# A change to a kernel

A Trainium2 kernel in raw Bass. Each change is traced through the code before it is run; then its result is given, and at the end why.

## The inputs

From the reference program:

~~~python
kernel_name = 'mk_seq_preln_d1_jaxref_r8_d4a0fb'
~~~

The reference program's inputs, by name, type and shape:

~~~text
L0_attn_x: float32 [2, 1024, 128]
L0_attn_Wq: float32 [512, 128]
L0_attn_Wk: float32 [512, 128]
L0_attn_Wv: float32 [1024, 128]
L0_attn_Wg: float32 [1024, 128]
L0_attn_Wo: float32 [128, 1024]
L0_attn_gn_weight: float32 [1024]
L0_attn_gn_bias: float32 [1024]
L0_ffn_centroids: float32 [8, 128]
L0_ffn_ln_g: float32 [8, 128]
L0_ffn_ln_b: float32 [8, 128]
L0_ffn_W1: float32 [8, 128, 512]
L0_ffn_b1: float32 [8, 512]
L0_ffn_W2: float32 [8, 512, 128]
L0_ffn_b2: float32 [8, 128]
~~~

## The kernel

This version passes the check below. Parts that the changes do not touch are left out, as marked.

~~~python
from contextlib import ExitStack
import numpy as np
import concourse.bass as bass
from concourse import mybir
F32 = mybir.dt.float32
F32R = mybir.dt.float32r
I32 = mybir.dt.int32
U32 = mybir.dt.uint32
ALU = mybir.AluOpType
ACT = mybir.ActivationFunctionType
AX = mybir.AxisListType
ds = bass.ds
P = 128
B, T, HID = 2, 1024, 128
H, D, V = 8, 64, 128
NC = T // P
HP = H // 2
E, F = 8, 512
FC = F // P
EPS = 1e-5
NTOK = B * T
NT = NTOK // P
SLOTS = NT + E - 1
SLOTW = SLOTS + 1
QT = NT
RING = 4
LEAD = RING + 1
LAG = LEAD + 1
_at = 0
def _col(n):
    global _at
    _at += n
    return slice(_at - n, _at)
C_ID = _col(P)
C_COS = _col(NC * D)
C_SIN = _col(NC * D)
C_GV = _col(H)
C_EPS = _col(H)
C_GCV = _col(HP * V)
C_MASK = _col(H * P)
C_PART = _col(1)
C_PAD = _col(1)
C_TRI = _col(P)
C_IOTA = _col(P)
C_SLOT = _col(SLOTW)
C_FIRST = _col(E)
C_STEP = _col(NT)
C_TOK = _col(NT)
C_ONES = _col(P)
C_ALL = _at
def constants():
# ... lines 52 to 56 left out
    cos = np.concatenate([np.cos(ang), np.cos(ang)], 1)
    sin = np.concatenate([-np.sin(ang), np.sin(ang)], 1)
    c[:, C_COS] = cos.reshape(NC, P, D).transpose(1, 0, 2).reshape(P, -1)
    c[:, C_SIN] = sin.reshape(NC, P, D).transpose(1, 0, 2).reshape(P, -1)
    gamma = 1.0 - 2.0 ** (-5.0 - np.arange(H, dtype=np.float64))
    c[:, C_GV] = gamma[None, :] ** (P - i)[:, None]
    c[:, C_EPS] = D * EPS * gamma[None, :] ** (-2.0 * i)[:, None]
    for half in range(2):
        c[half * D:(half + 1) * D, C_GCV] = np.repeat(gamma[half::2] ** P, V)
    causal = (i[None, :] >= i[:, None]).astype(np.float64)
    order = [2 * p + half for half in range(2) for p in range(HP)]
    c[:, C_MASK] = (causal[:, None, :] * gamma[order][None, :, None] ** -i[:, None, None].astype(np.float64)).reshape(P, -1)
    c[:, C_TRI] = i[:, None] < i[None, :]
    c[:, C_IOTA] = i
    c[:, C_PART] = i[:, None]
# ... lines 72 to 79 left out
def preln_retention_moe_kernel(nc, x_in, wqkvg_in, wo_in, gn_in, cen_in, lng_in, lnb_in,
                               w1_in, b1_in, w2_in, b2_in, const_in, out):
    ctx = ExitStack()
    with ctx:
        def sb(name, shape, dt=F32):
            return ctx.enter_context(nc.sbuf_tensor(name, shape, dt))
        def sem(name):
            return ctx.enter_context(nc.semaphore(name))
        payload = nc.dram_tensor("payload", (NTOK, 2 * HID), F32, kind="Internal").ap()
        cst = sb("cst", [P, C_ALL])
# ... lines 90 to 102 left out
        xn = sb("xn", [P, B, HID])
        xT_hi = sb("xT_hi", [P, B, P], F32R)
        xT_lo = sb("xT_lo", [P, B, P], F32R)
        rot = sb("rot", [P, 4, 512])
        rot_sin = sb("rot_sin", [P, 2, 512])
        kg = sb("kg", [P, B, 512])
        v_sb = sb("v_sb", [P, B, H * V])
        qkT = sb("qkT", [P, 4, 512])
        prob = sb("prob", [P, B, 2, 512])
        state = sb("state", [P, B, HP * V])
# ... lines 113 to 130 left out
        ve_u, rs_u, mean_u, nb_u = [small[:, 158 + 16 * k:174 + 16 * k].rearrange("p (b h) -> p b h", b=B) for k in range(4)]
        tmp_u = [small[:, 222 + 8 * k:230 + 8 * k] for k in range(3)]
        bankA, bankB, bankC, bankD = [ctx.enter_context(nc.psum_tensor(f"bank{c}", [P, 512], F32)) for c in "ABCD"]
        ring = [bankA, bankD, bankB, bankC]
        bankU = [[ctx.enter_context(nc.psum_tensor(f"bankU{b}{par}", [P, 512], F32)) for par in range(2)] for b in range(B)]
        route = sb("route", [P, 128])
        best, first, rank, tile_f, row_f = [route[:, 2 * k:2 * k + 2] for k in range(5)]
        eq, chosen, before, placed = [route[:, 16 + 16 * k:32 + 16 * k].rearrange("p (b e) -> p b e", b=B) for k in range(4)]
# ... lines 139 to 150 left out
        table = sb("table", [P, SLOTW + LAG, 2], U32)
# ... lines 152 to 157 left out
        resid = sgf[:, 1536:2048].rearrange("p (r n) -> p r n", r=RING)
        exT = sgf[:, 2048:2048 + 2 * P].rearrange("p (a t) -> p a t", a=2)
        hidT = sgf[:, 2560:3584].rearrange("p (a c t) -> p a c t", a=2, c=FC)
        w1_cur = sb("w1_cur", [P, 2, F])
        w2_cur = sb("w2_cur", [P, RING, F])
        b1_cur = sb("b1_cur", [P, RING, FC])
        ident = cst[:, C_ID]
        cos_t = cst[:, C_COS].rearrange("p (n d) -> p n d", d=D)
        sin_t = cst[:, C_SIN].rearrange("p (n d) -> p n d", d=D)
        mask_t = cst[:, C_MASK].rearrange("p (a n) -> p a n", a=2)
        x_in_sem = [sem(f"x_in_sem{i}") for i in range(2)]
        id_in = sem("id_in")
        c_in = [sem(f"c_in{i}") for i in range(2)]
        w_in = [sem(f"w_in{i}") for i in range(3)]
        small_in = sem("small_in")
        wo_in_sem = sem("wo_in_sem")
# ... lines 174 to 181 left out
        qk_mm, rot_mul, rot_add = sem("qk_mm"), sem("rot_mul"), sem("rot_add")
        v_mm, v_done = sem("v_mm"), sem("v_done")
        qkT_mm, qkT_done = sem("qkT_mm"), sem("qkT_done")
        sc_mm, sc_done = sem("sc_mm"), sem("sc_done")
        u_mm, u_var, u_rstd, z_done = sem("u_mm"), sem("u_var"), sem("u_rstd"), sem("z_done")
        kg_done, decayed, st_mm, st_done = sem("kg_done"), sem("decayed"), sem("st_mm"), sem("st_done")
        zT_mm, za_done, y_done, y_dve = sem("zT_mm"), sem("za_done"), sem("y_done"), sem("y_dve")
        wo_mm, x2_done = sem("wo_mm"), sem("x2_done")
        z_var, z_rstd, z_nb, z2_done, rn_done, rs_done = (sem(n) for n in ("z_var", "z_rstd", "z_nb", "z2_done", "rn_done", "rs_done"))
# ... lines 191 to 204 left out
        block = ctx.enter_context(nc.Block())
        @block.sync
        def _(sp):
            x_rows = x_in.rearrange("b (n p) d -> p b n d", p=P)
            for b in range(B):
                sp.dma_start(x_all[:, b, 0:2, :], x_rows[:, b, 0:2, :]).then_inc(x_in_sem[0], 16)
            sp.dma_start(cst[:, C_ID], const_in[:, C_ID]).then_inc(id_in, 16)
            for i in range(3):
                sp.dma_start(w_raw[:, 1024 * i:1024 * i + 1024], wqkvg_in[:, 1024 * i:1024 * i + 1024]).then_inc(w_in[i], 16)
            sp.dma_start(cst[:, P:C_GCV.start], const_in[:, P:C_GCV.start]).then_inc(c_in[0], 16)
            for b in range(B):
                sp.dma_start(x_all[:, b, 2:NC, :], x_rows[:, b, 2:NC, :]).then_inc(x_in_sem[1], 16)
            sp.dma_start(cst[:, C_GCV.start:C_ALL], const_in[:, C_GCV.start:C_ALL]).then_inc(c_in[1], 16)
            sp.dma_start(gn[:, :, :], gn_in).then_inc(small_in, 16)
            sp.dma_start(cen[:, :], cen_in).then_inc(small_in, 16)
            sp.dma_start(lng[:, :], lng_in).then_inc(small_in, 16)
            sp.dma_start(lnb[:, :], lnb_in).then_inc(small_in, 16)
            sp.dma_start(wo[:, :, :], wo_in).then_inc(wo_in_sem, 16)
            sp.dma_start(w1[:, :], w1_in).then_inc(w1_in_sem, 16)
            sp.dma_start(w2[:, :, :, :], w2_in).then_inc(w2_in_sem, 16)
            sp.dma_start(b1[:, :], b1_in).then_inc(b_in[0], 16)
            sp.dma_start(b2_rep[:, :], b2_in.partition_broadcast(P)).then_inc(b_in[1], 16)
            def store_rows(n):
                sp.wait_ge(rn_done, n)
                sp.wait_ge(rs_done, n)
                sp.dma_start(payload.rearrange("(b n p) c -> p b n c", b=B, p=P)[:, :, ds(n - 1, 1), :]
                             .rearrange("p b a c -> p b (a c)"), rows[:, :, :]).then_inc(pay_out, 16)
            with sp.Fori(1, NC + 1) as n:
                store_rows(n)
        @block.gpsimd
        def _(pool):
            chain = {"base": 0, "n": 0}
            def link(ins):
                chain["n"] += 1
                ins.then_inc(pool_chain, 1)
                pool.wait_ge(pool_chain, chain["base"] + chain["n"])
# ... lines 241 to 244 left out
            def rstd(out_ap, in_ap):
                return pool.tensor_tensor(out_ap, in_ap, half_row[:, 0:in_ap.shape[1]], ALU.pow)
            def rstd_heads(n, b):
                pool.wait_ge(u_var, 2 * n + b + 1)
                link(rstd(rs_u[:, b, :], ve_u[:, b, :]))
                pool.tensor_tensor(nb_u[:, b, :], mean_u[:, b, :], rs_u[:, b, :], ALU.mult).then_inc(u_rstd, 1)
            def decay_state(n, b):
                pool.wait_ge(u_mm, 2 * n + b + 1)
                pool.tensor_tensor(state[:, b, :], state[:, b, :], cst[:, C_GCV], ALU.mult).then_inc(decayed, 1)
            def rotate(n, i):
                pool.wait_ge(rot_mul, 4 * n + i + 1)
                pool.tensor_tensor(rot[:, i, :], rot[:, i, :], rot_sin[:, i % 2, :], ALU.add).then_inc(rot_add, 1)
            def gate(n, j):
                pool.wait_ge(za_done, 4 * n + j + 1)
                y = yT[:, 2 * j:2 * j + 2, :].rearrange("p h n -> p (h n)")
                pool.tensor_tensor(y, y, sg[:, ds(n % 2, 1), 2 * j:2 * j + 2, :].rearrange("p a h n -> p (a h n)"),
                                   ALU.mult).then_inc(y_done, 1)
            def weigh_keys(n, b):
                pool.wait_ge(rot_add, 4 * n + 2 * b + 2)
                pool.tensor_tensor(kg[:, b, :].rearrange("p (h d) -> p h d", h=H),
                                   rot[:, 2 * b + 1, :].rearrange("p (h d) -> p h d", h=H),
                                   cst[:, C_GV].unsqueeze(2).broadcast_to([P, H, D]), ALU.mult).then_inc(kg_done, 1)
            def step(n, prev2, prev, cur, next1, next2):
                if prev:
                    gate(n - 1, 0)
                if next1:
                    for i in range(4):
                        rotate(n + 1, i)
                if prev:
                    if cur:
                        gate(n - 1, 1)
                    gate(n - 1, 2)
                    if cur:
                        gate(n - 1, 3)
                if cur:
                    rstd_heads(n, 0)
                    if prev and next1:
                        decay_state(n, 0)
                        decay_state(n, 1)
                    rstd_heads(n, 1)
                if prev:
                    pool.wait_ge(z_var, n)
                    rstd(rs_z, tmp_z[2]).then_inc(z_rstd, 1)
                    pool.wait_ge(z_rstd, 2 * n - 1)
                    link(pool.tensor_tensor(pool_z, rs_z, rs_z, ALU.mult))
                    link(pool.tensor_tensor(pool_z, pool_z, var_z, ALU.mult))
                    link(pool.tensor_tensor(pool_z, pool_z, eps_x[:, 0:B], ALU.add))
                    rstd(rs2_z, pool_z).then_inc(z_rstd, 1)
                    if prev2:
                        pool.wait_ge(pay_out, 16 * n - 16)
                    pool.wait_ge(z2_done, n)
                    pool.tensor_tensor(rows[:, :, 0:HID], x2[:, :, :], z2[:, :, :], ALU.add).then_inc(rs_done, 1)
                if next2:
                    for b in range(B):
                        pool.wait_ge(st_mm, 2 * n + b + 1)
                        weigh_keys(n + 1, b)
            def rstd_x(i, c):
                pool.wait_ge(x_var, i + 1)
                link(rstd(rs_x[:, c], ve_x[:, c]))
                pool.tensor_tensor(nb_x[:, c], mean_x[:, c], rs_x[:, c], ALU.mult).then_inc(x_nb, 1)
            rstd_x(0, slice(0, 2 * B))
            for i in range(4):
                rotate(0, i)
            for b in range(B):
                weigh_keys(0, b)
            rstd_x(1, slice(2 * B, NT))
            step(0, False, False, True, True, True)
            step(1, False, True, True, True, True)
# ... lines 313 to 323 left out
            def place(t, slot):
                pool.tensor_tensor(at[:, slot, :], table[:, ds(t, 1), :].rearrange("p a w -> p (a w)"), zero_u[:, :],
                                   ALU.add).then_inc(row_placed, 1)
            def gather(j, slot):
                pool.indirect_dma_start(out=erow[:, j, :], out_offset=None, in_=payload,
                                        in_offset=bass.IndirectOffsetOnAxis(ap=at[:, slot, 1:2], axis=0),
                                        bounds_check=last_token, oob_is_err=False).then_inc(e_in[j], 16)
            def scatter(j):
                pool.indirect_dma_start(out=out.rearrange("b t d -> (b t) d"), in_=eout[:, j, :], in_offset=None,
                                        out_offset=bass.IndirectOffsetOnAxis(ap=at[:, (j + 1) % RING, 0:1], axis=0),
                                        bounds_check=last_token, oob_is_err=False).then_inc(e_out[j], 16)
# ... lines 335 to 388 left out
            def x_high(n):
                act.wait_ge(xT_mm, n + 1)
                act.activation(xT_hi[:, :, :].rearrange("p b t -> p (b t)"), bankU[0][1][:, 0:B * P], ACT.Copy).then_inc(xT_hi_done, 1)
# ... lines 392 to 410 left out
            def copy_z2(n, bank):
                act.wait_ge(z2T_mm, n + 1)
                act.activation(z2T[:, :, :].rearrange("p b t -> p (b t)"), bank[:, 0:B * P], ACT.Copy).then_inc(z2T_done, 1)
            def copy_logits(n, bank):
                act.wait_ge(lg_mm, n + 1)
                act.activation(logit[:, :, :].rearrange("p b e -> p (b e)"), bank[:, 256:256 + B * E], ACT.Copy).then_inc(lg_done, 1)
            def copy_v(n):
                for i in range(4):
                    act.wait_ge(v_mm, 4 * n + i + 1)
                    act.activation(v_sb[:, i // 2, 512 * (i % 2):512 * (i % 2) + 512], ring[i][:, :], ACT.Copy).then_inc(v_done, 1)
            def copy_qk(n):
                for i in range(4):
                    act.wait_ge(qkT_mm, 4 * n + i + 1)
                    act.activation(qkT[:, i, :], ring[i][:, :], ACT.Copy).then_inc(qkT_done, 1)
            def step(n, prev2, prev, cur, next1, next2):
                if prev:
                    for j in range(4):
                        weigh_heads(n - 1, j)
                        if j == 1 and not cur:
                            copy_logits(n - 2, bankB)
                if next1:
                    open_gate(n + 1, prev)
                if next2:
                    normalise_x(n + 2)
                if cur:
                    normalise_heads(n, 0)
                if next1:
                    copy_v(n + 1)
                if prev and next1:
                    copy_z2(n - 1, bankU[0][0])
                if next2:
                    x_high(n + 2)
                if next1:
                    copy_qk(n + 1)
                if prev and next1:
                    copy_logits(n - 1, bankU[0][0])
                if cur:
                    normalise_heads(n, 1)
                if not next1:
                    copy_z2(n - 1, bankB)
                if not cur:
                    copy_logits(n - 1, bankB)
# ... lines 453 to 496 left out
        def _(pe):
# ... lines 498 to 501 left out
            def x_turn(n):
                pe.wait_ge(xn_done, n + 1)
                for b in range(B):
                    mm = pe.transpose(bankU[0][1][:, b * P:(b + 1) * P], xn[:, b, :], ident)
                mm.then_inc(xT_mm, 1)
            def project_qk(n, free, values):
                pe.wait_ge(xT_lo_done, n + 1)
                for i in range(4):
                    pe.wait_ge(free, values[i])
                    s = slice(1024 + 512 * (i % 2), 1536 + 512 * (i % 2))
                    split3(ring[i][:, :], xT_hi[:, i // 2, :], xT_lo[:, i // 2, :], w_hi[:, s], w_lo[:, s]).then_inc(qk_mm, 1)
# ... lines 513 to 524 left out
            def project_v(n, prev3, prev2, prev):
                for i in range(4):
                    if not prev:
                        pe.wait_ge(rot_mul, 4 * n + i + 1)
                    elif i == 0:
                        if prev2:
                            pe.wait_ge(x2_done, n - 1)
                        else:
                            pe.wait_ge(sg_done, 4 * n + 1)
                    elif i >= 2:
                        pe.wait_ge(st_done, 2 * n - 3 + i)
                    elif prev3:
                        pe.wait_ge(ids_add, n - 2)
                    else:
                        pe.wait_ge(sg_done, 4 * n + 2)
                    s = slice(2048 + 512 * (i % 2), 2560 + 512 * (i % 2))
                    split3(ring[i][:, :], xT_hi[:, i // 2, :], xT_lo[:, i // 2, :], w_hi[:, s], w_lo[:, s]).then_inc(v_mm, 1)
            def turn_z(n, logits_read, has_x):
                pe.wait_ge(z_done, 2 * n + 2)
                for j in range(4):
                    if j == 0 and logits_read is not None:
                        pe.wait_ge(lg_done, logits_read)
                    if j == 1 and has_x:
                        pe.wait_ge(xT_lo_done, n + 3)
                    for h in (2 * j, 2 * j + 1):
                        for b in range(B):
                            c = (h % 2) * 256 + b * P
                            mm = pe.transpose(bankU[j // 2][j % 2][:, c:c + P], z[:, b, h * V:(h + 1) * V], ident)
                    mm.then_inc(zT_mm, 1)
            def turn_qk(n):
                for i in range(4):
                    pe.wait_ge(rot_add, 4 * n + i + 1)
                    pe.wait_ge(v_done, 4 * n + i + 1)
                    for p in range(HP):
                        mm = pe.transpose(ring[i][:, p * P:(p + 1) * P], rot[:, i, p * P:(p + 1) * P], ident)
                    mm.then_inc(qkT_mm, 1)
            def rank_tokens(n, bank):
                pe.wait_ge(chosen_done, n + 1)
                o = bank[:, 0:B * E]
                pe.matmul(o, cst[:, C_TRI], chosen.rearrange("p b e -> p (b e)"), start=True, stop=False)
                pe.matmul(o, cst[:, C_ONES], before.rearrange("p b e -> p (b e)"), start=False, stop=True).then_inc(rank_mm, 1)
            def spread_tokens(n):
                pe.wait_ge(one_done, n + 1)
# ... lines 568 to 571 left out
            def scores(n, b):
                pe.wait_ge(qkT_done, 4 * n + 2 * b + 2)
                for h in range(H):
                    par, p = h % 2, h // 2
                    q = qkT[par * D:(par + 1) * D, 2 * b, p * P:(p + 1) * P]
                    k = qkT[par * D:(par + 1) * D, 2 * b + 1, p * P:(p + 1) * P]
                    mm = pe.matmul(ring[2 * b + par][:, p * P:(p + 1) * P], k, q, start=True, stop=True)
                    if h >= H - 2:
                        mm.then_inc(sc_mm, 1)
            def project_out_pair(n, j):
                if j % 2 == 0:
                    pe.wait_ge(y_done, 4 * n + j // 2 + 1)
                else:
                    pe.wait_ge(y_dve, j // 2 + 1)
                for h in (2 * j, 2 * j + 1):
                    for b in range(B):
                        mm = pe.matmul([bankC, bankU[0][0]][b][:, 0:HID], yT[:, h, b * P:(b + 1) * P], wo[:, h, :],
                                       start=(h == 0), stop=(h == H - 1))
                return mm
# ... lines 591 to 597 left out
            def retain(n, b, prev):
# ... lines 599 to 608 left out
                for p in range(HP):
                    for par in range(2):
                        h = 2 * p + par
                        mm = pe.matmul(bankU[b][par][:, p * V:(p + 1) * V], prob[:, b, par, p * P:(p + 1) * P],
                                       v_sb[:, b, h * V:(h + 1) * V], start=not prev, stop=True, skip_group_check=True)
                mm.then_inc(u_mm, 1)
            def update_state(n, b):
                pe.wait_ge(kg_done, 2 * n + b + 1)
                pe.wait_ge(sg_done, 4 * n + 7 + b)
                for h in range(H):
                    par, p = h % 2, h // 2
                    mm = pe.matmul([bankB, bankC][b][par * D:(par + 1) * D, p * V:(p + 1) * V],
                                   kg[:, b, h * D:(h + 1) * D], v_sb[:, b, h * V:(h + 1) * V], start=True, stop=True)
                mm.then_inc(st_mm, 1)
            def turn_z2(n, bank):
                pe.wait_ge(z2_done, n + 1)
                for b in range(B):
                    mm = pe.transpose(bank[:, b * P:(b + 1) * P], z2[:, b, :], ident)
                mm.then_inc(z2T_mm, 1)
            def logits(n, bank):
                pe.wait_ge(z2T_done, n + 1)
                for b in range(B):
                    mm = pe.matmul(bank[:, 256 + b * E:256 + (b + 1) * E], z2T[:, b, :], cen[:, :], start=True, stop=True)
                mm.then_inc(lg_mm, 1)
            def step(n, prev2, prev, cur, next1, next2):
                if cur:
                    scores(n, 0)
                    scores(n, 1)
                if next1:
                    project_qk(n + 1, sc_done, [4 * n + i + 1 for i in range(4)])
                if prev:
                    turn_z(n - 1, (n - 1 if cur else n - 2) if prev2 else None, next1)
                if not cur:
                    logits(n - 2, bankB)
                    pe.wait_ge(rank_read, n - 2)
# ... lines 644 to 676 left out
                    project_out_pair(n - 1, 2)
                    project_out_pair(n - 1, 3).then_inc(wo_mm, 1)
                if next1:
                    update_state(n, 0)
                    update_state(n, 1)
                    project_v(n + 1, prev2, prev, True)
                    if prev:
                        pe.wait_ge(z_done, 2 * n + 1)
# ... lines 685 to 695 left out
                    pe.wait_ge(z_done, 2 * n + 1)
                    x_turn(n + 2)
                if next1:
                    turn_qk(n + 1)
                if next1 and prev:
                    logits(n - 1, bankU[0][0])
            pe.wait_ge(id_in, 16)
            x_turn(0)
            pe.wait_ge(w_lo_done, 1)
# ... lines 705 to 707 left out
            pe.wait_ge(w_lo_done, 3)
            project_v(0, False, False, False)
            x_turn(1)
            turn_qk(0)
            step(0, False, False, True, True, True)
            pe.wait_ge(c_in[1], 16)
            pe.wait_ge(small_in, 64)
            pe.wait_ge(wo_in_sem, 16)
            step(1, False, True, True, True, True)
            with pe.Fori(2, NC - 2) as n:
                step(n, True, True, True, True, True)
            step(NC - 2, True, True, True, True, False)
            step(NC - 1, True, True, True, False, False)
            step(NC, True, True, False, False, False)
            pe.wait_ge(chosen_done, NC)
            for i, a in enumerate((before, chosen)):
                mm = pe.matmul(bankC[:, 0:E], cst[:, C_ONES], a[:, B - 1, :], start=(i == 0), stop=(i == 1))
            mm.then_inc(totals_mm, 1)
            pe.wait_ge(x2_done, NC)
            rank_tokens(NC - 1, bankA)
# ... lines 728 to 776 left out
        def _(eng):
            chain = {"base": 0, "n": 0}
            def link(ins):
                chain["n"] += 1
                ins.then_inc(dve, 1)
                eng.wait_ge(dve, chain["base"] + chain["n"])
            def merge_stats(st, mean, tmp):
                eng.tensor_tensor(tmp[0], st[:, :, 1], st[:, :, 4], ALU.subtract)
                eng.tensor_tensor(tmp[1], st[:, :, 2], st[:, :, 5], ALU.add)
                link(eng.tensor_tensor(tmp[2], st[:, :, 1], st[:, :, 4], ALU.add))
                eng.tensor_scalar(mean, tmp[2], -0.5, None, ALU.mult)
                link(eng.tensor_tensor(tmp[0], tmp[0], tmp[0], ALU.mult))
                link(eng.scalar_tensor_tensor(out=tmp[1], in0=tmp[0], scalar=P / 4.0, in1=tmp[1], op0=ALU.mult, op1=ALU.add))
            def x_low(n):
                eng.wait_ge(xT_hi_done, n + 1)
                eng.tensor_tensor(xT_lo[:, :, :].rearrange("p b t -> p (b t)"), bankU[0][1][:, 0:B * P],
                                  xT_hi[:, :, :].rearrange("p b t -> p (b t)").bitcast(F32), ALU.subtract).then_inc(xT_lo_done, 1)
            def rotate(n, i, prev):
                eng.wait_ge(qk_mm, 4 * n + i + 1)
                src = ring[i][:, :].rearrange("p (h d) -> p h d", h=H)
                cos = cos_t[:, ds(n, 1), :].broadcast_to([P, H, D])
                if i % 2 and prev:
                    eng.wait_ge(kg_done, 2 * n - 1 + i // 2)
                eng.tensor_tensor(rot[:, i, :].rearrange("p (h d) -> p h d", h=H), src, cos, ALU.mult)
                if i >= 2:
                    eng.wait_ge(rot_add, 4 * n + i - 1)
                swapped = ring[i][:, :].rearrange("p (h s d) -> p h s d", h=H, s=2)[:, :, ::-1, :]
                sin = sin_t[:, ds(n, 1), :].rearrange("p a (s d) -> p a s d", s=2).broadcast_to([P, H, 2, D // 2])
                eng.tensor_tensor(rot_sin[:, i % 2, :].rearrange("p (h s d) -> p h s d", h=H, s=2), swapped, sin,
                                  ALU.mult).then_inc(rot_mul, 1)
            def head_stats(n, b):
                eng.wait_ge(u_mm, 2 * n + b + 1)
                for h in range(H):
                    ins = eng.bn_stats(st_u[:, b, h, :], bankU[b][h % 2][:, (h // 2) * V:(h // 2 + 1) * V])
                link(ins)
                merge_stats(st_u[:, b, :, :], mean_u[:, b, :], tmp_u)
                eng.scalar_tensor_tensor(out=ve_u[:, b, :], in0=tmp_u[1], scalar=1.0 / V, in1=cst[:, C_EPS],
                                         op0=ALU.mult, op1=ALU.add).then_inc(u_var, 1)
            def gate(n, j):
                eng.wait_ge(za_done, 4 * n + j + 1)
                y = yT[:, 2 * j:2 * j + 2, :].rearrange("p h n -> p (h n)")
                eng.tensor_tensor(y, y, sg[:, n % 2, 2 * j:2 * j + 2, :].rearrange("p h n -> p (h n)"), ALU.mult).then_inc(y_dve, 1)
            def state_add(n, b, has_prev):
                eng.wait_ge(st_mm, 2 * n + b + 1)
                bank = [bankB, bankC][b]
                if has_prev:
                    eng.wait_ge(decayed, 2 * n - 2 + b + 1)
                    ins = eng.tensor_tensor(state[:, b, :], bank[:, :], state[:, b, :], ALU.add)
                else:
                    ins = eng.tensor_copy(state[:, b, :], bank[:, :])
                ins.then_inc(st_done, 1)
            def per_token(ap, n):
                return ap.unsqueeze(2).broadcast_to([P, B, n])
            def place_tokens(n, bank):
                eng.wait_ge(rank_mm, n + 1)
                eng.tensor_tensor(placed, bank[:, 0:B * E].rearrange("p (b e) -> p b e", b=B), chosen,
                                  ALU.mult).then_inc(rank_read, 1)
                eng.wait_ge(rank_read, n + 1)
                link(eng.tensor_reduce(rank, placed, AX.X, ALU.add))
                link(eng.tensor_copy(rank_i[:, 0:2], rank))
                eng.tensor_scalar(rank_i[:, 2:4], rank_i[:, 0:2], 7, None, ALU.logical_shift_right)
                link(eng.tensor_scalar(rank_i[:, 4:6], rank_i[:, 0:2], P - 1, None, ALU.bitwise_and))
                eng.tensor_tensor(placed, chosen, per_token(cst[:, C_TOK][:, ds(n * B, B)], E), ALU.mult)
                link(eng.tensor_copy(route[:, 6:10], rank_i[:, 2:6]))
                link(eng.tensor_tensor(same_tile, cst[:, C_IOTA][:, 0:QT].unsqueeze(1).broadcast_to([P, B, QT]),
                                       per_token(tile_f, QT), ALU.is_equal))
                eng.tensor_tensor(one_row[:, :, :], cst[:, C_IOTA].unsqueeze(1).broadcast_to([P, B, P]), per_token(row_f, P), ALU.is_equal)
                eng.tensor_tensor(one_tile[:, :, :, :], placed.unsqueeze(3).broadcast_to([P, B, E, QT]),
                                  same_tile.unsqueeze(2).broadcast_to([P, B, E, QT]), ALU.mult).then_inc(one_done, 1)
            def add_tokens(n):
                eng.wait_ge(ids_mm, n + 1)
                eng.tensor_tensor(ids[:, :], ids[:, :], bankD[:, 0:P], ALU.add).then_inc(ids_add, 1)
# ... lines 849 to 858 left out
            def step(n, prev2, prev, cur, next1, next2):
                if cur:
                    for i in range(4):
                        eng.wait_ge(sc_mm, 4 * n + i + 1)
                        eng.tensor_tensor(prob[:, i // 2, i % 2, :], ring[i][:, :], mask_t[:, i % 2, :], ALU.mult).then_inc(sc_done, 1)
                if not cur:
                    gate(n - 1, 1)
                if prev2:
                    choose(n - 2)
                if not cur:
                    gate(n - 1, 3)
                if next1:
                    for i in range(4):
                        rotate(n + 1, i, True)
                if prev2 and (next1 or not cur):
                    place_tokens(n - 2, bankA)
                if cur:
                    head_stats(n, 0)
                    head_stats(n, 1)
                if prev2 and next1:
                    add_tokens(n - 2)
                if cur and not next1:
                    place_tokens(n - 2, bankC)
                if prev:
                    eng.wait_ge(wo_mm, n)
                    if cur:
                        eng.tensor_tensor(x2[:, :, :], x_all[:, :, ds(n - 1, 1), :].rearrange("p b a d -> p b (a d)"),
                                          bankA[:, 0:B * HID].rearrange("p (b d) -> p b d", b=B), ALU.add).then_inc(x2_done, 1)
                    else:
                        for b in range(B):
                            ins = eng.tensor_tensor(x2[:, b, :], x_all[:, b, n - 1, :], [bankC, bankU[0][0]][b][:, 0:HID], ALU.add)
                        ins.then_inc(x2_done, 1)
                    eng.wait_ge(x2_done, n)
                    for b in range(B):
                        ins = eng.bn_stats(st_z[:, b, :], x2[:, b, :])
                    link(ins)
                    merge_stats(st_z, mean_z, tmp_z)
                    eng.tensor_scalar(var_z, tmp_z[1], 1.0 / P, None, ALU.mult)
                    eng.tensor_scalar(tmp_z[2], tmp_z[1], 1.0 / P, EPS, ALU.mult, ALU.add).then_inc(z_var, 1)
                if next1:
                    state_add(n, 0, prev)
                    state_add(n, 1, prev)
                if prev:
                    eng.wait_ge(z_rstd, 2 * n - 1)
                    for b in range(B):
                        ins = eng.tensor_scalar(z2[:, b, :], x2[:, b, :], mean_z[:, b:b + 1], rs_z[:, b:b + 1], ALU.add, ALU.mult)
                    ins.then_inc(z2_done, 1)
                    eng.wait_ge(z2_done, n)
                    if prev2:
                        eng.wait_ge(pay_out, 16 * n - 16)
                    eng.wait_ge(z_rstd, 2 * n)
                    for b in range(B):
                        ins = eng.tensor_scalar(rows[:, b, HID:2 * HID], z2[:, b, :], rs2_z[:, b:b + 1], None, ALU.mult)
                    ins.then_inc(rn_done, 1)
                if cur and not next1:
                    add_tokens(n - 2)
                if next2:
                    x_low(n + 2)
            def x_stats(i, n0, n1):
                eng.wait_ge(x_in_sem[i], 16 * B)
                for n in range(n0, n1):
                    for b in range(B):
                        ins = eng.bn_stats(st_x[:, n * B + b, :], x_all[:, b, n, :])
                link(ins)
                c = slice(n0 * B, n1 * B)
                merge_stats(st_x[:, c, :], mean_x[:, c], [t[:, c] for t in tmp_x])
                eng.tensor_scalar(ve_x[:, c], tmp_x[1][:, c], 1.0 / P, EPS, ALU.mult, ALU.add).then_inc(x_var, 1)
# ... lines 926 to 932 left out
                eng.tensor_tensor(w_lo[:, s], w_raw[:, s], w_hi[:, s].bitcast(F32), ALU.subtract).then_inc(w_lo_done, 1)
                if i == 0:
                    x_low(0)
            eng.wait_ge(c_in[0], 16)
            eng.wait_ge(c_in[1], 16)
            for i in range(4):
                rotate(0, i, False)
            x_stats(1, 2, NC)
            x_low(1)
            step(0, False, False, True, True, True)
            step(1, False, True, True, True, True)
            links = 5 + 4 + 2 * 4 + 6
            base = chain["n"]
            with eng.Fori(2, NC - 2) as n:
                chain.update(base=(n - 2) * links + base, n=0)
                step(n, True, True, True, True, True)
                assert chain["n"] == links, chain["n"]
# ... lines 950 to 1001 left out
            def expert(k):
                return eng.value_load(expert_i[0:1, ds(k, 1)], min_val=0, max_val=E - 1)
# ... lines 1004 to 1026 left out
def kernel(L0_attn_x, L0_attn_Wq, L0_attn_Wk, L0_attn_Wv, L0_attn_Wg, L0_attn_Wo, L0_attn_gn_weight, L0_attn_gn_bias,
# ... lines 1028 to 1030 left out
    def a(v):
        return np.asarray(v)
# ... lines 1033 to 1048 left out
    args = [nc.dram_tensor(f"in_{n}", v.shape, mybir.dt.from_np(v.dtype), kind="ExternalInput").ap() for n, v in ins.items()]
    out = nc.dram_tensor("out", (B, T, HID), F32, kind="ExternalOutput").ap()
# ... lines 1051 to 1054 left out
~~~

## The check

Each version is built for the chip and then run in the instruction-level simulator with its race detector on. The run must end, and the outputs must be finite and agree with the reference within bounds. A version can fail by a data race, a semaphore race, a deadlock, NaN or inf, wrong values, a read of memory that it has not written, or a refusal by the build. The simulator fills memory that was never written with NaN and refuses most reads of bytes that still belong to an earlier tile. The race detector takes semaphore waits and drains, with what follows from them, as order. Queue order serves between TensorE's matmuls and transposes, except in the row-tile case below; on another engine it does not order a compute instruction's write after an earlier compute instruction's read, whatever the distance. It also counts as data races, when nothing orders them, two engines on one PSUM bank and 32-partition quadrant, reads included; two matmuls from different row tiles of one tiling mode into one bank and quadrant; and two Pool instructions in which different Q7 cores both read or both write the same 16 partitions, the cores being counted from each operand's start partition. A wait on an engine's compute instruction covers its earlier compute instructions. Most reads of SBUF or PSUM bytes last written under another tensor's name are refused, padding included.

## Change 1, to the kernel above

~~~diff
--- before.py
+++ after.py
@@ -34,10 +34,10 @@
 C_ID = _col(P)
 C_COS = _col(NC * D)
 C_SIN = _col(NC * D)
-C_GV = _col(H)
-C_EPS = _col(H)
-C_GCV = _col(HP * V)
-C_MASK = _col(H * P)
+C_EPS = _col(NC * H)
+C_KCOS = _col(NC * H * D // 2)
+C_KSIN = _col(NC * H * D)
+C_MASK = _col(P)
 C_PART = _col(1)
 C_PAD = _col(1)
 C_TRI = _col(P)
@@ -59,13 +59,13 @@
     c[:, C_COS] = cos.reshape(NC, P, D).transpose(1, 0, 2).reshape(P, -1)
     c[:, C_SIN] = sin.reshape(NC, P, D).transpose(1, 0, 2).reshape(P, -1)
     gamma = 1.0 - 2.0 ** (-5.0 - np.arange(H, dtype=np.float64))
-    c[:, C_GV] = gamma[None, :] ** (P - i)[:, None]
-    c[:, C_EPS] = D * EPS * gamma[None, :] ** (-2.0 * i)[:, None]
-    for half in range(2):
-        c[half * D:(half + 1) * D, C_GCV] = np.repeat(gamma[half::2] ** P, V)
-    causal = (i[None, :] >= i[:, None]).astype(np.float64)
-    order = [2 * p + half for half in range(2) for p in range(HP)]
-    c[:, C_MASK] = (causal[:, None, :] * gamma[order][None, :, None] ** -i[:, None, None].astype(np.float64)).reshape(P, -1)
+    t = np.arange(T, dtype=np.float64) - T // 2
+    rise = (gamma[None, :] ** -t[:, None]).reshape(NC, P, H).transpose(1, 0, 2)
+    c[:, C_EPS] = (D * EPS * rise * rise).reshape(P, -1)
+    for cols, table in ((C_KCOS, cos[:, 0:D // 2]), (C_KSIN, sin)):
+        table = table.astype(np.float64).reshape(NC, P, 1, -1).transpose(1, 0, 2, 3)
+        c[:, cols] = (rise[:, :, :, None] * table).reshape(P, -1)
+    c[:, C_MASK] = i[None, :] >= i[:, None]
     c[:, C_TRI] = i[:, None] < i[None, :]
     c[:, C_IOTA] = i
     c[:, C_PART] = i[:, None]
@@ -103,9 +103,9 @@
         xn = sb("xn", [P, B, HID])
         xT_hi = sb("xT_hi", [P, B, P], F32R)
         xT_lo = sb("xT_lo", [P, B, P], F32R)
-        rot = sb("rot", [P, 4, 512])
+        rot_q = sb("rot_q", [P, B, 512])
+        rot_k = sb("rot_k", [P, 2, B, 512])
         rot_sin = sb("rot_sin", [P, 2, 512])
-        kg = sb("kg", [P, B, 512])
         v_sb = sb("v_sb", [P, B, H * V])
         qkT = sb("qkT", [P, 4, 512])
         prob = sb("prob", [P, B, 2, 512])
@@ -158,15 +158,25 @@
         resid = sgf[:, 1536:2048].rearrange("p (r n) -> p r n", r=RING)
         exT = sgf[:, 2048:2048 + 2 * P].rearrange("p (a t) -> p a t", a=2)
         hidT = sgf[:, 2560:3584].rearrange("p (a c t) -> p a c t", a=2, c=FC)
-        w1_cur = sb("w1_cur", [P, 2, F])
-        w2_cur = sb("w2_cur", [P, RING, F])
+        w1_cur = qkT[:, 0:2, :]
+        w2_cur = v_sb[:, :, :].rearrange("p b (r n) -> p (b r) n", n=F)
         b1_cur = sb("b1_cur", [P, RING, FC])
         ident = cst[:, C_ID]
         cos_t = cst[:, C_COS].rearrange("p (n d) -> p n d", d=D)
         sin_t = cst[:, C_SIN].rearrange("p (n d) -> p n d", d=D)
-        mask_t = cst[:, C_MASK].rearrange("p (a n) -> p a n", a=2)
+        kcos_t = cst[:, C_KCOS].rearrange("p (n h d) -> p n h d", n=NC, h=H)
+        ksin_t = cst[:, C_KSIN].rearrange("p (n m) -> p n m", n=NC)
+        eps_t = cst[:, C_EPS].rearrange("p (n h) -> p n h", n=NC)
+        mask_t = cst[:, C_MASK].unsqueeze(1).broadcast_to([P, HP, P])
+        def rotated(n, i):
+            if i % 2 == 0:
+                return rot_q[:, i // 2, :]
+            return rot_k[:, ds(n % 2, 1), i // 2, :].rearrange("p a m -> p (a m)")
+        def rotated_at(odd, i):
+            return rot_k[:, odd, i // 2, :] if i % 2 else rot_q[:, i // 2, :]
         x_in_sem = [sem(f"x_in_sem{i}") for i in range(2)]
         id_in = sem("id_in")
+        k_in = [sem(f"k_in{i}") for i in range(2)]
         c_in = [sem(f"c_in{i}") for i in range(2)]
         w_in = [sem(f"w_in{i}") for i in range(3)]
         small_in = sem("small_in")
@@ -184,7 +194,7 @@
         qkT_mm, qkT_done = sem("qkT_mm"), sem("qkT_done")
         sc_mm, sc_done = sem("sc_mm"), sem("sc_done")
         u_mm, u_var, u_rstd, z_done = sem("u_mm"), sem("u_var"), sem("u_rstd"), sem("z_done")
-        kg_done, decayed, st_mm, st_done = sem("kg_done"), sem("decayed"), sem("st_mm"), sem("st_done")
+        st_mm, st_done = sem("st_mm"), sem("st_done")
         zT_mm, za_done, y_done, y_dve = sem("zT_mm"), sem("za_done"), sem("y_done"), sem("y_dve")
         wo_mm, x2_done = sem("wo_mm"), sem("x2_done")
         z_var, z_rstd, z_nb, z2_done, rn_done, rs_done = (sem(n) for n in ("z_var", "z_rstd", "z_nb", "z2_done", "rn_done", "rs_done"))
@@ -205,21 +215,29 @@
         block = ctx.enter_context(nc.Block())
         @block.sync
         def _(sp):
+            def load_keys_table(n0, n1, done):
+                for cols in (C_KCOS, C_KSIN):
+                    w = (cols.stop - cols.start) // NC
+                    s = slice(cols.start + n0 * w, cols.start + n1 * w)
+                    sp.dma_start(cst[:, s], const_in[:, s]).then_inc(done, 16)
             x_rows = x_in.rearrange("b (n p) d -> p b n d", p=P)
             for b in range(B):
                 sp.dma_start(x_all[:, b, 0:2, :], x_rows[:, b, 0:2, :]).then_inc(x_in_sem[0], 16)
             sp.dma_start(cst[:, C_ID], const_in[:, C_ID]).then_inc(id_in, 16)
             for i in range(3):
                 sp.dma_start(w_raw[:, 1024 * i:1024 * i + 1024], wqkvg_in[:, 1024 * i:1024 * i + 1024]).then_inc(w_in[i], 16)
-            sp.dma_start(cst[:, P:C_GCV.start], const_in[:, P:C_GCV.start]).then_inc(c_in[0], 16)
+            sp.dma_start(cst[:, P:C_KCOS.start], const_in[:, P:C_KCOS.start]).then_inc(c_in[0], 16)
+            load_keys_table(0, 1, c_in[0])
             for b in range(B):
                 sp.dma_start(x_all[:, b, 2:NC, :], x_rows[:, b, 2:NC, :]).then_inc(x_in_sem[1], 16)
-            sp.dma_start(cst[:, C_GCV.start:C_ALL], const_in[:, C_GCV.start:C_ALL]).then_inc(c_in[1], 16)
+            sp.dma_start(cst[:, C_MASK.start:C_ALL], const_in[:, C_MASK.start:C_ALL]).then_inc(c_in[1], 16)
             sp.dma_start(gn[:, :, :], gn_in).then_inc(small_in, 16)
             sp.dma_start(cen[:, :], cen_in).then_inc(small_in, 16)
             sp.dma_start(lng[:, :], lng_in).then_inc(small_in, 16)
             sp.dma_start(lnb[:, :], lnb_in).then_inc(small_in, 16)
             sp.dma_start(wo[:, :, :], wo_in).then_inc(wo_in_sem, 16)
+            load_keys_table(1, 2, k_in[0])
+            load_keys_table(2, NC, k_in[1])
             sp.dma_start(w1[:, :], w1_in).then_inc(w1_in_sem, 16)
             sp.dma_start(w2[:, :, :, :], w2_in).then_inc(w2_in_sem, 16)
             sp.dma_start(b1[:, :], b1_in).then_inc(b_in[0], 16)
@@ -248,39 +266,28 @@
                 pool.wait_ge(u_var, 2 * n + b + 1)
                 link(rstd(rs_u[:, b, :], ve_u[:, b, :]))
                 pool.tensor_tensor(nb_u[:, b, :], mean_u[:, b, :], rs_u[:, b, :], ALU.mult).then_inc(u_rstd, 1)
-            def decay_state(n, b):
-                pool.wait_ge(u_mm, 2 * n + b + 1)
-                pool.tensor_tensor(state[:, b, :], state[:, b, :], cst[:, C_GCV], ALU.mult).then_inc(decayed, 1)
             def rotate(n, i):
                 pool.wait_ge(rot_mul, 4 * n + i + 1)
-                pool.tensor_tensor(rot[:, i, :], rot[:, i, :], rot_sin[:, i % 2, :], ALU.add).then_inc(rot_add, 1)
+                pool.tensor_tensor(rotated(n, i), rotated(n, i), rot_sin[:, i % 2, :], ALU.add).then_inc(rot_add, 1)
             def gate(n, j):
                 pool.wait_ge(za_done, 4 * n + j + 1)
                 y = yT[:, 2 * j:2 * j + 2, :].rearrange("p h n -> p (h n)")
                 pool.tensor_tensor(y, y, sg[:, ds(n % 2, 1), 2 * j:2 * j + 2, :].rearrange("p a h n -> p (a h n)"),
                                    ALU.mult).then_inc(y_done, 1)
-            def weigh_keys(n, b):
-                pool.wait_ge(rot_add, 4 * n + 2 * b + 2)
-                pool.tensor_tensor(kg[:, b, :].rearrange("p (h d) -> p h d", h=H),
-                                   rot[:, 2 * b + 1, :].rearrange("p (h d) -> p h d", h=H),
-                                   cst[:, C_GV].unsqueeze(2).broadcast_to([P, H, D]), ALU.mult).then_inc(kg_done, 1)
             def step(n, prev2, prev, cur, next1, next2):
                 if prev:
                     gate(n - 1, 0)
+                    if cur:
+                        gate(n - 1, 1)
                 if next1:
                     for i in range(4):
                         rotate(n + 1, i)
                 if prev:
-                    if cur:
-                        gate(n - 1, 1)
                     gate(n - 1, 2)
                     if cur:
                         gate(n - 1, 3)
                 if cur:
                     rstd_heads(n, 0)
-                    if prev and next1:
-                        decay_state(n, 0)
-                        decay_state(n, 1)
                     rstd_heads(n, 1)
                 if prev:
                     pool.wait_ge(z_var, n)
@@ -294,10 +301,6 @@
                         pool.wait_ge(pay_out, 16 * n - 16)
                     pool.wait_ge(z2_done, n)
                     pool.tensor_tensor(rows[:, :, 0:HID], x2[:, :, :], z2[:, :, :], ALU.add).then_inc(rs_done, 1)
-                if next2:
-                    for b in range(B):
-                        pool.wait_ge(st_mm, 2 * n + b + 1)
-                        weigh_keys(n + 1, b)
             def rstd_x(i, c):
                 pool.wait_ge(x_var, i + 1)
                 link(rstd(rs_x[:, c], ve_x[:, c]))
@@ -305,8 +308,6 @@
             rstd_x(0, slice(0, 2 * B))
             for i in range(4):
                 rotate(0, i)
-            for b in range(B):
-                weigh_keys(0, b)
             rstd_x(1, slice(2 * B, NT))
             step(0, False, False, True, True, True)
             step(1, False, True, True, True, True)
@@ -551,12 +552,12 @@
                             c = (h % 2) * 256 + b * P
                             mm = pe.transpose(bankU[j // 2][j % 2][:, c:c + P], z[:, b, h * V:(h + 1) * V], ident)
                     mm.then_inc(zT_mm, 1)
-            def turn_qk(n):
+            def turn_qk(n, odd):
                 for i in range(4):
                     pe.wait_ge(rot_add, 4 * n + i + 1)
                     pe.wait_ge(v_done, 4 * n + i + 1)
                     for p in range(HP):
-                        mm = pe.transpose(ring[i][:, p * P:(p + 1) * P], rot[:, i, p * P:(p + 1) * P], ident)
+                        mm = pe.transpose(ring[i][:, p * P:(p + 1) * P], rotated_at(odd, i)[:, p * P:(p + 1) * P], ident)
                     mm.then_inc(qkT_mm, 1)
             def rank_tokens(n, bank):
                 pe.wait_ge(chosen_done, n + 1)
@@ -612,13 +613,12 @@
                         mm = pe.matmul(bankU[b][par][:, p * V:(p + 1) * V], prob[:, b, par, p * P:(p + 1) * P],
                                        v_sb[:, b, h * V:(h + 1) * V], start=not prev, stop=True, skip_group_check=True)
                 mm.then_inc(u_mm, 1)
-            def update_state(n, b):
-                pe.wait_ge(kg_done, 2 * n + b + 1)
+            def update_state(n, b, odd):
                 pe.wait_ge(sg_done, 4 * n + 7 + b)
                 for h in range(H):
                     par, p = h % 2, h // 2
                     mm = pe.matmul([bankB, bankC][b][par * D:(par + 1) * D, p * V:(p + 1) * V],
-                                   kg[:, b, h * D:(h + 1) * D], v_sb[:, b, h * V:(h + 1) * V], start=True, stop=True)
+                                   rotated_at(odd, 2 * b + 1)[:, h * D:(h + 1) * D], v_sb[:, b, h * V:(h + 1) * V], start=True, stop=True)
                 mm.then_inc(st_mm, 1)
             def turn_z2(n, bank):
                 pe.wait_ge(z2_done, n + 1)
@@ -630,14 +630,14 @@
                 for b in range(B):
                     mm = pe.matmul(bank[:, 256 + b * E:256 + (b + 1) * E], z2T[:, b, :], cen[:, :], start=True, stop=True)
                 mm.then_inc(lg_mm, 1)
-            def step(n, prev2, prev, cur, next1, next2):
+            def step(n, odd, prev2, prev, cur, next1, next2):
                 if cur:
                     scores(n, 0)
                     scores(n, 1)
+                if prev:
+                    turn_z(n - 1, (n - 1 if cur else n - 2) if prev2 else None, next1)
                 if next1:
                     project_qk(n + 1, sc_done, [4 * n + i + 1 for i in range(4)])
-                if prev:
-                    turn_z(n - 1, (n - 1 if cur else n - 2) if prev2 else None, next1)
                 if not cur:
                     logits(n - 2, bankB)
                     pe.wait_ge(rank_read, n - 2)
@@ -677,8 +677,8 @@
                     project_out_pair(n - 1, 2)
                     project_out_pair(n - 1, 3).then_inc(wo_mm, 1)
                 if next1:
-                    update_state(n, 0)
-                    update_state(n, 1)
+                    update_state(n, 0, odd)
+                    update_state(n, 1, odd)
                     project_v(n + 1, prev2, prev, True)
                     if prev:
                         pe.wait_ge(z_done, 2 * n + 1)
@@ -696,7 +696,7 @@
                     pe.wait_ge(z_done, 2 * n + 1)
                     x_turn(n + 2)
                 if next1:
-                    turn_qk(n + 1)
+                    turn_qk(n + 1, 1 - odd)
                 if next1 and prev:
                     logits(n - 1, bankU[0][0])
             pe.wait_ge(id_in, 16)
@@ -708,17 +708,18 @@
             pe.wait_ge(w_lo_done, 3)
             project_v(0, False, False, False)
             x_turn(1)
-            turn_qk(0)
-            step(0, False, False, True, True, True)
+            turn_qk(0, 0)
+            step(0, 0, False, False, True, True, True)
             pe.wait_ge(c_in[1], 16)
             pe.wait_ge(small_in, 64)
             pe.wait_ge(wo_in_sem, 16)
-            step(1, False, True, True, True, True)
-            with pe.Fori(2, NC - 2) as n:
-                step(n, True, True, True, True, True)
-            step(NC - 2, True, True, True, True, False)
-            step(NC - 1, True, True, True, False, False)
-            step(NC, True, True, False, False, False)
+            step(1, 1, False, True, True, True, True)
+            with pe.Fori(1, NC // 2 - 1) as m:
+                for odd in range(2):
+                    step(2 * m + odd, odd, True, True, True, True, True)
+            step(NC - 2, 0, True, True, True, True, False)
+            step(NC - 1, 1, True, True, True, False, False)
+            step(NC, 0, True, True, False, False, False)
             pe.wait_ge(chosen_done, NC)
             for i, a in enumerate((before, chosen)):
                 mm = pe.matmul(bankC[:, 0:E], cst[:, C_ONES], a[:, B - 1, :], start=(i == 0), stop=(i == 1))
@@ -791,18 +792,20 @@
                 eng.wait_ge(xT_hi_done, n + 1)
                 eng.tensor_tensor(xT_lo[:, :, :].rearrange("p b t -> p (b t)"), bankU[0][1][:, 0:B * P],
                                   xT_hi[:, :, :].rearrange("p b t -> p (b t)").bitcast(F32), ALU.subtract).then_inc(xT_lo_done, 1)
-            def rotate(n, i, prev):
+            def rotate(n, i):
                 eng.wait_ge(qk_mm, 4 * n + i + 1)
-                src = ring[i][:, :].rearrange("p (h d) -> p h d", h=H)
-                cos = cos_t[:, ds(n, 1), :].broadcast_to([P, H, D])
-                if i % 2 and prev:
-                    eng.wait_ge(kg_done, 2 * n - 1 + i // 2)
-                eng.tensor_tensor(rot[:, i, :].rearrange("p (h d) -> p h d", h=H), src, cos, ALU.mult)
+                src = ring[i][:, :].rearrange("p (h s d) -> p h s d", h=H, s=2)
+                dst = rotated(n, i).rearrange("p (h s d) -> p h s d", h=H, s=2)
+                if i % 2:
+                    cos = kcos_t[:, ds(n, 1), :, :].rearrange("p a h d -> p (a h) d").unsqueeze(2).broadcast_to([P, H, 2, D // 2])
+                    sin = ksin_t[:, ds(n, 1), :].rearrange("p a (h s d) -> p (a h) s d", h=H, s=2)
+                else:
+                    cos = cos_t[:, ds(n, 1), :].rearrange("p a (s d) -> p a s d", s=2).broadcast_to([P, H, 2, D // 2])
+                    sin = sin_t[:, ds(n, 1), :].rearrange("p a (s d) -> p a s d", s=2).broadcast_to([P, H, 2, D // 2])
+                eng.tensor_tensor(dst, src, cos, ALU.mult)
                 if i >= 2:
                     eng.wait_ge(rot_add, 4 * n + i - 1)
-                swapped = ring[i][:, :].rearrange("p (h s d) -> p h s d", h=H, s=2)[:, :, ::-1, :]
-                sin = sin_t[:, ds(n, 1), :].rearrange("p a (s d) -> p a s d", s=2).broadcast_to([P, H, 2, D // 2])
-                eng.tensor_tensor(rot_sin[:, i % 2, :].rearrange("p (h s d) -> p h s d", h=H, s=2), swapped, sin,
+                eng.tensor_tensor(rot_sin[:, i % 2, :].rearrange("p (h s d) -> p h s d", h=H, s=2), src[:, :, ::-1, :], sin,
                                   ALU.mult).then_inc(rot_mul, 1)
             def head_stats(n, b):
                 eng.wait_ge(u_mm, 2 * n + b + 1)
@@ -810,7 +813,8 @@
                     ins = eng.bn_stats(st_u[:, b, h, :], bankU[b][h % 2][:, (h // 2) * V:(h // 2 + 1) * V])
                 link(ins)
                 merge_stats(st_u[:, b, :, :], mean_u[:, b, :], tmp_u)
-                eng.scalar_tensor_tensor(out=ve_u[:, b, :], in0=tmp_u[1], scalar=1.0 / V, in1=cst[:, C_EPS],
+                eng.scalar_tensor_tensor(out=ve_u[:, b, :], in0=tmp_u[1], scalar=1.0 / V,
+                                         in1=eps_t[:, ds(n, 1), :].rearrange("p a h -> p (a h)"),
                                          op0=ALU.mult, op1=ALU.add).then_inc(u_var, 1)
             def gate(n, j):
                 eng.wait_ge(za_done, 4 * n + j + 1)
@@ -820,7 +824,6 @@
                 eng.wait_ge(st_mm, 2 * n + b + 1)
                 bank = [bankB, bankC][b]
                 if has_prev:
-                    eng.wait_ge(decayed, 2 * n - 2 + b + 1)
                     ins = eng.tensor_tensor(state[:, b, :], bank[:, :], state[:, b, :], ALU.add)
                 else:
                     ins = eng.tensor_copy(state[:, b, :], bank[:, :])
@@ -860,7 +863,8 @@
                 if cur:
                     for i in range(4):
                         eng.wait_ge(sc_mm, 4 * n + i + 1)
-                        eng.tensor_tensor(prob[:, i // 2, i % 2, :], ring[i][:, :], mask_t[:, i % 2, :], ALU.mult).then_inc(sc_done, 1)
+                        eng.tensor_tensor(prob[:, i // 2, i % 2, :].rearrange("p (h n) -> p h n", h=HP),
+                                          ring[i][:, :].rearrange("p (h n) -> p h n", h=HP), mask_t, ALU.mult).then_inc(sc_done, 1)
                 if not cur:
                     gate(n - 1, 1)
                 if prev2:
@@ -869,7 +873,7 @@
                     gate(n - 1, 3)
                 if next1:
                     for i in range(4):
-                        rotate(n + 1, i, True)
+                        rotate(n + 1, i)
                 if prev2 and (next1 or not cur):
                     place_tokens(n - 2, bankA)
                 if cur:
@@ -933,13 +937,15 @@
                 eng.tensor_tensor(w_lo[:, s], w_raw[:, s], w_hi[:, s].bitcast(F32), ALU.subtract).then_inc(w_lo_done, 1)
                 if i == 0:
                     x_low(0)
-            eng.wait_ge(c_in[0], 16)
+            eng.wait_ge(c_in[0], 48)
             eng.wait_ge(c_in[1], 16)
             for i in range(4):
-                rotate(0, i, False)
+                rotate(0, i)
             x_stats(1, 2, NC)
             x_low(1)
+            eng.wait_ge(k_in[0], 32)
             step(0, False, False, True, True, True)
+            eng.wait_ge(k_in[1], 32)
             step(1, False, True, True, True, True)
             links = 5 + 4 + 2 * 4 + 6
             base = chain["n"]
~~~

### Trace

1. Hunks in order.
- Columns: `C_GV` and `C_GCV` go, `C_EPS` becomes 64, `C_KCOS` 2048, `C_KSIN` 4096, `C_MASK` 128.
- `constants()`: `rise = gamma ** -t`, t from -512 to 511.
- Buffers: `rot` and `kg` become `rot_q` [P,2,512] and `rot_k` [P,2,2,512]. `w1_cur` and `w2_cur` become views of `qkT` and `v_sb`.
- Views `kcos_t`, `ksin_t`, `eps_t`, a broadcast `mask_t`, and helpers `rotated`, `rotated_at`.
- Semaphores: `k_in` x2 added, `kg_done` and `decayed` removed.
- Sync: table loads split.
- Pool: `decay_state` and `weigh_keys` gone, `gate(n - 1, 1)` moved before the rotates.
- PE: `turn_qk` and `update_state` take parity, `turn_z` precedes `project_qk`, loop unrolled by two.
- DVE: `rotate`, `head_stats`, `state_add`, the mask product and the load waits.

2. Algebra. The old scores carried gamma^(-j) inside the chunk, and the state carried gamma^(P-j), decayed by gamma^P. Now a key at absolute t carries gamma^(-t), so the state is a plain sum. The output row is the true one times gamma^(-t_q). Normalisation divides that out if eps scales by gamma^(-2t), and `D * EPS * rise * rise` does so. Does it leave fp32 range? The fastest head has gamma = 31/32, and gamma^(-511) is about e^16.2, or 1e7. The low end is about 9e-8, its square 8e-15, and eps there about 5e-18. All are normal fp32. The mask `i[None, :] >= i[:, None]` has the key on the partition, as before.

3. Table layout. `rise` is (P,NC,H) and the table (P,NC,1,32 or 64). Products flatten as (n h d), matching `kcos_t` [P,8,8,32] and `ksin_t` [P,8,512]. Both halves of `cos` are equal, so the stride-0 s dimension is right. `sin` keeps its sign halves and meets `src[:, :, ::-1, :]`. The eps slice for n has H values.

4. Load counts. `c_in[0]` gets 16 + 2·16 = 48, and DVE waits 48. The first transfer covers `P:C_KCOS.start`, thus cos, sin and eps. `load_keys_table(0, 1)` brings n=0. `k_in[0]` reaches 32 for n=1, waited before step 0, which runs `rotate(1)`. `k_in[1]` reaches 32 for n=2..7, waited before step 1, which runs `rotate(2)`. Column widths 256 and 512 per n tile the ranges exactly. Each wait is for the full total, as the Trainium skill's DMA page on semaphores requires. The mask and tail come under `c_in[1]`, waited by DVE and PE.

5. Operand legality. `kcos_t` becomes [8, 2 (step 0), 32], three free dimensions. The passing swapped operand already has three that do not merge. The remaining patterns merge or match it. `rot_k[:, ds(n % 2, 1), i // 2, :]` reduces to [P,512] like the `sg` slice. The mask product has [P,4,128] on all three operands. Every operand of Pool's compute instructions is in SBUF.

6. Does DVE overwrite `rot_k` too soon? `rotate(n+1)` in step n writes parity (n+1)%2, last read by `turn_qk(n-1)` and `update_state(n-1)`. DVE step n-1 ran `state_add(n-1)`, which waits `st_mm` 2n-1 and 2n. PE completes in order, so both readers are finished. For n=5: writes parity 0, readers from chunk 4, `st_mm` 9 and 10 met in step 4. For n=0 and n=1, parity 1 is fresh, and parity 0 is freed by `st_mm` 1, 2. At n=6, parity 1 has chunk 5 behind `st_mm` 11, 12. Closed.

7. `rot_q` stays single. `rotate(n+1, 0)` follows DVE's wait on `sc_mm` 4n+4, whose matmuls come after `turn_qk(n)` on PE. The same chain passes through `rot_add` 4n+4, so Pool has finished with `rot_sin` too. Within a chunk, `rot_add, 4 * n + i - 1` protects the reused half.

8. Parity on PE. `Fori(1, NC // 2 - 1)` gives m = 1, 2, thus n = 2, 3, 4, 5, the old range. Step n=3 has odd=1: `update_state(3, b, 1)` reads rot_k[1], and `turn_qk(4, 0)` reads rot_k[0], where `rotated(4, i)` wrote. The tail uses odd = 0, 1, 0 for 6, 7, 8. `update_state` lost `kg_done`, but `turn_qk(n)` earlier waited all four `rot_add` values, and all four `v_done`.

9. State without `decayed`. `state_add(n)` reads what `state_add(n-1)` wrote on the same engine, which needs a wait. After the latter, `project_v(n)` waits `st_done` 2n-1 and 2n, then come `turn_qk(n)`, `scores(n)`, and DVE waits `sc_mm`. The `link` waits lie between as well. Against the state reads in `retain(n)` (partly left out), `st_mm` comes from later matmuls on PE. The first chunk is `tensor_copy`.

10. Could early `turn_z(n-1)` deadlock? It needs `z_done` 2n, `lg_done` n-1 and `xT_lo_done` n+2. These are posted by ACT step n-1 (`normalise_heads(n-1,1)`, `copy_logits(n-2)`) and DVE step n-1 (`x_low(n+1)`). None needs `project_qk(n+1)`. At n=1: `z_done` 2, no logits wait, `xT_lo_done` 3 from `x_low(2)` in step 0. The same waits free bankU: head 0 and 1 statistics, ACT reads, x turns.

11. Pool's moved gate. It waits `za_done` 4(n-1)+2 from ACT's first work in step n, fed by `turn_z(n-1)`. Had `turn_z` stayed behind `project_qk`, the gate would only be later; with it ahead, rotates cannot be blocked by a PE that needs them. `y_done` still counts j = 0, 1, 2, 3, so users of those values (`open_gate`, `project_out`, left out) meet the same gates. Removing `decay_state` and `weigh_keys` touches no `link`, and the DVE count 23 is unchanged.

12. Expert aliases. `qkT[:, 0:2, :]` is [P,2,512], and the `v_sb` view is [P,4,512]; both keep one tensor name. Last readers are `scores(7)` and `retain(7)`. `fetch_weights` is partly left out, but `expert(k)` comes from `expert_i`, which rests on the routing totals. Those matmuls follow `step(NC)` on PE, so first writes are after both readers, provided the fetch follows that value. Whether another left-out alias shares `v_sb` cannot be seen.

13. Space. Constants +19,136 B, rotation +4,096, `kg` -4,096, weights -12,288: net +6,848 B per partition. The total cannot be formed.

14. Weighing: no printed line yields a fault. The riskiest new access is DVE's write of `rot_k` against `update_state(n-1)`, closed by `eng.wait_ge(st_mm, 2 * n + b + 1)`. Residual doubt is space and hidden aliases. The forecast is a pass.

Verdict before the run: it passes the check (chance of passing: 83 in 100).

### Result

The version passed the check. It also gave the right result on a Trainium2 chip.

## Why change 1 passed

A near version failed with a data race:

~~~text
RaceCondition: Single-core race (core 0)
READ(cst) without proper synchronization with prior op WRITE(cst) that updates k_in to 16, but this READ only waited on k_in >= 0. The prior op is SDMA packets on HWDGE queue of SP (qSPDynamicHW) engines 0,1,2,3,4,5,6,7,8,9,10,11,12,13,14,15 (#17 on engine 0).
Prior Instruction I-69 :  SP DMACopy out=[dt.float32@cst_set+1728:[[7938, 128], [1, 1536]]] in=[dt.float32@in_constants_set+1728:[[7938, 128], [1, 1536]]] queue=qSPDynamicHW mode=Copy oob_is_err=True cce_op=AluOpType.bypass single_packet=False ant_dge_precooked=True  update:S[k_in]+=16
[cut]
~~~

From that version to this one:

~~~diff
--- before.py
+++ after.py
@@ -176,5 +176,6 @@
             return rot_k[:, odd, i // 2, :] if i % 2 else rot_q[:, i // 2, :]
         x_in_sem = [sem(f"x_in_sem{i}") for i in range(2)]
-        id_in, k_in = sem("id_in"), sem("k_in")
+        id_in = sem("id_in")
+        k_in = [sem(f"k_in{i}") for i in range(2)]
         c_in = [sem(f"c_in{i}") for i in range(2)]
         w_in = [sem(f"w_in{i}") for i in range(3)]
@@ -215,4 +216,9 @@
         @block.sync
         def _(sp):
+            def load_keys_table(n0, n1, done):
+                for cols in (C_KCOS, C_KSIN):
+                    w = (cols.stop - cols.start) // NC
+                    s = slice(cols.start + n0 * w, cols.start + n1 * w)
+                    sp.dma_start(cst[:, s], const_in[:, s]).then_inc(done, 16)
             x_rows = x_in.rearrange("b (n p) d -> p b n d", p=P)
             for b in range(B):
@@ -222,7 +228,5 @@
                 sp.dma_start(w_raw[:, 1024 * i:1024 * i + 1024], wqkvg_in[:, 1024 * i:1024 * i + 1024]).then_inc(w_in[i], 16)
             sp.dma_start(cst[:, P:C_KCOS.start], const_in[:, P:C_KCOS.start]).then_inc(c_in[0], 16)
-            for cols in (C_KCOS, C_KSIN):
-                s = slice(cols.start, cols.start + (cols.stop - cols.start) // 4)
-                sp.dma_start(cst[:, s], const_in[:, s]).then_inc(c_in[0], 16)
+            load_keys_table(0, 1, c_in[0])
             for b in range(B):
                 sp.dma_start(x_all[:, b, 2:NC, :], x_rows[:, b, 2:NC, :]).then_inc(x_in_sem[1], 16)
@@ -233,7 +237,6 @@
             sp.dma_start(lnb[:, :], lnb_in).then_inc(small_in, 16)
             sp.dma_start(wo[:, :, :], wo_in).then_inc(wo_in_sem, 16)
-            for cols in (C_KCOS, C_KSIN):
-                s = slice(cols.start + (cols.stop - cols.start) // 4, cols.stop)
-                sp.dma_start(cst[:, s], const_in[:, s]).then_inc(k_in, 16)
+            load_keys_table(1, 2, k_in[0])
+            load_keys_table(2, NC, k_in[1])
             sp.dma_start(w1[:, :], w1_in).then_inc(w1_in_sem, 16)
             sp.dma_start(w2[:, :, :, :], w2_in).then_inc(w2_in_sem, 16)
@@ -941,9 +944,10 @@
             x_stats(1, 2, NC)
             x_low(1)
+            eng.wait_ge(k_in[0], 32)
             step(0, False, False, True, True, True)
+            eng.wait_ge(k_in[1], 32)
             step(1, False, True, True, True, True)
             links = 5 + 4 + 2 * 4 + 6
             base = chain["n"]
-            eng.wait_ge(k_in, 32)
             with eng.Fori(2, NC - 2) as n:
                 chain.update(base=(n - 2) * links + base, n=0)
~~~

The easiest place to break was the split key-table load. DVE `rotate(n + 1, i)` in step n reads slice n + 1 of `kcos_t` and `ksin_t`, so slice 2 is first read inside `step(1, ...)`. `eng.wait_ge(k_in[1], 32)` stands before that call, and `eng.wait_ge(k_in[0], 32)` stands before step 0, whose rotates read slice 1. Slice 0 is under `c_in[0]`, 48.

The near version loaded slices 0 and 1 under `c_in[0]` and the other six under one `k_in`, but waited `eng.wait_ge(k_in, 32)` only before the `Fori`, after step 1. The message names a DMA write of 1536 columns from 1728. Since 128 + 512 + 512 + 64 + 512 = 1728 and 2048 · 3/4 = 1536, that is cosine slices 2 to 7. The read "only waited on k_in >= 0". The reader is cut off; it is likely the odd `rotate(2, i)` in step 1.

The deciding rule is in the message: the read needs proper synchronization with the DMA's write, here by a wait on the DMA's semaphore. The DMA page adds that only the full count shows the data landed; two loads of 16 make 32. The near version on a chip: not run.

The trace in hindsight. The forecast was right. Step 4 decided it: it matched 48, 32 and 32 to slices 0, 1 and 2 to 7, and placed each wait before the step that reads the slice. Step 14 named `rot_k` as the riskiest access; the near run shows the table wait was at least as exposed, and step 4 had closed it. Steps 9, 11 and 12 rest partly on left-out lines (`retain`, `open_gate`, `project_out`, `fetch_weights`), and step 13 could form no total. The pass settles space for the build, and the aliases of `qkT` and `v_sb` for the checker. The chip run gave the right result.

To carry over. When a constant table's load is split by loop index and the compute runs one index ahead, check for each slice that the full-count wait precedes the first step that reads it, including the peeled steps before the loop.
